# A change to a kernel

A Trainium2 kernel in raw Bass. Each change is traced through the code before it is run; then its result is given, and at the end why.

## The inputs

The reference program's inputs, by name, type and shape:

~~~text
x: float32 [625, 768]
src: int32 [10000]
dst: int32 [10000]
edge_type_34: int32 [10000]
edge_type_8: int32 [10000]
L0_gnn_W1: float32 [8, 768, 768]
L0_gnn_root1: float32 [768, 768]
L0_gnn_b1: float32 [768]
L0_gnn_W2: float32 [8, 768, 768]
L0_gnn_root2: float32 [768, 768]
L0_gnn_b2: float32 [768]
L1_gnn_W_rel: float32 [34, 768, 768]
L1_gnn_W_root: float32 [768, 768]
L1_gnn_b_rgcn: float32 [768]
L1_gnn_W_gcn: float32 [768, 768]
L1_gnn_b_gcn: float32 [768]
L2_gnn_W1: float32 [768, 768]
L2_gnn_a_src1: float32 [8, 96]
L2_gnn_a_dst1: float32 [8, 96]
L2_gnn_b1: float32 [768]
L2_gnn_W2: float32 [768, 768]
L2_gnn_a_src2: float32 [1, 768]
L2_gnn_a_dst2: float32 [1, 768]
L2_gnn_b2: float32 [768]
L3_gnn_W: float32 [64, 64]
L3_gnn_attn_l: float32 [1, 12, 64]
L3_gnn_attn_r: float32 [1, 12, 64]
L3_gnn_W_res: float32 [64, 64]
~~~

## The kernel

This version passes the check below. Parts that the changes do not touch are left out, as marked.

~~~python
from contextlib import ExitStack
import concourse.bass as bass
from concourse import mybir
ALU = mybir.AluOpType
ACT = mybir.ActivationFunctionType
AX = mybir.AxisListType
F32 = mybir.dt.float32
F32R = mybir.dt.float32r
F16 = mybir.dt.float16
I32 = mybir.dt.int32
P = 128
N, D, E = 625, 768, 10000
NG = -(-N // P)
NP = NG * P
LAST = N - (NG - 1) * P
KT = D // P
HALF = D // 2
# ... lines 18 to 21 left out
H2, C2 = 8, 96
# ... lines 23 to 30 left out
GB = 6
# ... lines 32 to 38 left out
CW = NP // 2
EPS = 1e-5
ds = bass.ds
def gnn_kernel(nc, a, out):
    ctx = ExitStack()
    with ctx:
# ... lines 45 to 49 left out
        hT_hi = sb("hT_hi", [P, KT, NP], F32R)
        hT_lo = sb("hT_lo", [P, KT, NP], F32R)
# ... lines 52 to 61 left out
        with nc.sbuf_tensor("arena_head", [P, 1280], F32):
            with nc.sbuf_tensor("mrow", [P, 2, NP], F32R) as mrow:
# ... lines 64 to 66 left out
        arena = sb("arena", [P, 6528 + GB * D])
        cg_hi, cg_lo = (arena_r[:, 4608 + NG * NP * i:4608 + NG * NP * (i + 1)].rearrange("p (g n) -> p g n", g=NG) for i in range(2))
        raw = arena[:, 0:4608].rearrange("p (b k n) -> p b k n", b=2, k=KT)
        ust = arena[:, 4608:6528].rearrange("p (g n) -> p g n", g=NG)
        gat = arena[:, 6528:6528 + GB * D].rearrange("p (b n) -> p b n", b=GB)
        ring = arena[:, 6528 - (RB - GB) * D:6528 + GB * D].rearrange("p (b n) -> p b n", b=RB)
        rowS = arena[:, 0:1280].rearrange("p (b n) -> p b n", b=2)
        zt = arena[:, 2560:5760].rearrange("p (b n) -> p b n", b=NG)
# ... lines 75 to 80 stand in the diff
                pass
        with nc.sbuf_tensor("onehot_r", [P, MB, P], F32R) as onehot_r:
            pass
        onehot = sb("onehot", [P, MB, P])
        late_hi, late_lo = (t[:].rearrange("p k n -> p (k n)")[:, 0:MB * D].rearrange("p (b n) -> p b n", b=MB)
                            for t in (hT_hi, hT_lo))
        def parts_of(ph):
            return (late_hi, late_lo) if ph == 2 else (msg[:, 0], msg[:, 1])
        cl_hi, cl_lo = (t[:].rearrange("p j k n -> p (j k n)")[:, 0:NG * NP].rearrange("p (g n) -> p g n", g=NG) for t in (w_hi, w_lo))
        counts = sb("counts", [P, 2, NG, NP])
# ... lines 91 to 97 left out
        vec = sb("vec", [P, 2, D])
# ... lines 99 to 103 left out
        has, rank, key, urow = (ctw[:, NP * i:NP * (i + 1)] for i in range(4))
        ov_f = ctw[0:1, NP * 4:NP * 4 + 4 * TO * R1].rearrange("p (a b) -> p a b", a=4)
        ov_cmp = gat[0:1].rearrange("p b n -> p (b n)").bitcast(F16)[:, 0:NV * TO * R1].rearrange("p (a b) -> p a b", a=NV)
        hasT = counts[:, 1].rearrange("p g n -> p (g n)")[:, NP * 4 + 4 * TO * R1:NP * 4 + 4 * TO * R1 + NG * R1]
        src_rows = h[:, 0:2 * TC, :]
        hc = [[t[:].rearrange("p k n -> p (k n)")[:, KT * TC * P * i:KT * TC * P * (i + 1)].rearrange("p (k n) -> p k n", k=KT)
               for t in (hT_hi, hT_lo)] for i in range(2)]
        hv_hi, hv_lo = (t[:].rearrange("p k n -> p (k n)")[:, 0:KT * P].rearrange("p (k n) -> p k n", k=KT)
                        for t in (hT_hi, hT_lo))
# ... lines 113 to 173 left out
        ident = sb("ident", [P, P])
        iota = sb("iota", [P, P + 2])
        iota16 = sb("iota16", [P, NP + 1], F16)
# ... lines 177 to 184 left out
        al_all = sb("al", [P, NG * 4 * H3])
# ... lines 186 to 190 left out
        bd = arena[:, 8832:9088].rearrange("p (k n) -> p k n", k=2)
        bd_hi = sb("bd_hi", [P, 2, P], F32R)
        bd_lo = sb("bd_lo", [P, 2, P], F32R)
        sc_f = arena[:, 9600:9600 + SCW]
        bd_sum = arena[:, 9856:9856 + P]
        sc_p = arena[:, 10000:10000 + D]
        w64 = arena[0:64, 9088:9344].rearrange("p (k n) -> p k n", k=2)
        ps = ctx.enter_context(nc.psum_tensor("ps", [P, 8, 512], F32))
        psf = ps[:].rearrange("p b n -> p (b n)")
        U = nc.dram_tensor("U", [R1 * NP, D], F32, kind="Internal").ap()
        UMAIN = R1 * TO * P
        urow_d = nc.dram_tensor("urow_d", [R1 * NP, 1], F32, kind="Internal").ap()
        h_d = nc.dram_tensor("h_d", [NP, D], F32, kind="Internal").ap()
        kinv_d = nc.dram_tensor("kinv_d", [NP, R0 + R1], F32, kind="Internal").ap()
        rows_d = nc.dram_tensor("rows_d", [3, 2 * H3, NP], F32, kind="Internal").ap()
        S = {n: sem(n) for n in (
            "x_dma edges_in nop w64_in consts vec_ok ln_var ln_std ln_h hT_tp hT_hi hT_lo "
            "w_hi w_first w_lo steps evac pool_idx msg_oh msg_hi msg_lo agg_pe acc_out "
            "srt_rs srt_ps srt_rhs srt_mm srt_tab cnt_oh cnt_pe k_inv kinv_st w_pr w_done "
            "key_ok key_tp ov_ok urow_st urow_ok u_zero l_oh l_pe l_ix h_st hc_tp hc_hi hc_lo "
            "v_in v_hi v_lo v_mm v_ev "
            "c_oh c_pe ct_tp ct_cp ct_lo deg_ok deg_sq gcn_y gcn_mm gcn_ev x_ok ln_c ln_cc ct_ln cl_hi "
            "elu_v elu_m elu_e bd_tp bd_ok ft_mm ft_ev chain").split()}
        w_in = [sem("w_in0"), sem("w_in1")]
        v_in = [sem("v_in0"), sem("v_in1")]
        u_st = [sem(f"u_st{g}") for g in range(NG)]
        hc_in = [sem("hc_in0"), sem("hc_in1")]
        vw_in = [[sem(f"vw_in{k}{j}") for j in range(2)] for k in range(2)]
        v_st = [sem(f"v_st{j}") for j in range(2)]
# ... lines 220 to 226 stand in the diff
        Q_C1, Q_C2 = 0, 2 * (R0 + 1)
        Q_L1 = 2 * Q_C2
        Q_GCN = Q_L1 + 2 * (R1 + 1)
        Q_G1, Q_G2 = Q_GCN + 2, Q_GCN + 4
        Q_END = Q_G2 + 2
        Q_REL = Q_L1 + 2
        S_REL = NG * Q_REL
        S_SKIP = 2 * R1 * (NG - TC)
        Q_SPLIT = {Q_G1: Q_G2, Q_G2: Q_END}
        ST_C1, ST_C2, ST_L1 = 0, 2 * R0, 4 * R0
        def terms(b):
            return ps[:, 4 * b:4 * b + 2, 0:NP // 2]
# ... lines 239 to 250 left out
        assert ZN * ZR >= UMAIN - R0 * NP
# ... lines 252 to 259 left out
        def sums(c0, g=None):
            if g is None:
                return ps[:, 0:NG, :] if c0 == 0 else psf[:, 512 * NG:512 * NG + 256 * NG].rearrange("p (g n) -> p g n", g=NG)
            return psf[:, ds(512 * g, 512)] if c0 == 0 else psf[:, ds(512 * NG + 256 * g, 256)]
        @block.sync
        def _(sp):
# ... lines 266 to 276 left out
            def store(it, o, r, hf):
                for g in range(NG):
                    sp.wait_ge(S["evac"], 5 * (o + 2 * it) + g + 3)
                    sp.dma_start(U[ds(r * NP + g * P, P), hf * HALF:(hf + 1) * HALF], ust[:, g, :]).then_inc(u_st[g], 16)
            def phase(Wr, root, o, nr, after):
# ... lines 282 to 296 left out
                if o == Q_C2:
# ... lines 298 to 300 left out
                    sp.dma_start(urow_d.rearrange("(r n) o -> r (n o)", n=NP), urow).then_inc(S["urow_st"], 16)
# ... lines 302 to 309 left out
            def vector(name, v):
                if v >= 2:
                    sp.wait_ge(S["vec_ok"], v - 1)
# ... lines 313 to 317 left out
                sp.dma_start(vec[:, v % 2, :], src.partition_broadcast(P)).then_inc(v_in[v % 2], 16)
# ... lines 319 to 338 left out
            def store_rel(it, j):
                for g in range(TC):
                    sp.wait_ge(S["evac"], S_REL + 2 * TC * it + TC * j + g + 3)
# ... lines 342 to 362 left out
            each_further(sp, n_ov, further_w)
            sp.wait_ge(S["w_lo"], Q_REL + 2 * R1 + 2)
            sp.wait_ge(S["v_lo"], n_ov * 2 + 2)
            for k in range(2):
                load(0, Q_GCN + k, halves(a["L1_gnn_W_gcn"], k))
            vector("L1_gnn_b_gcn", 3)
            for k in range(2):
# ... lines 370 to 387 stand in the diff
                        spread(rows_d[n, ds(2 * it + j + 2, 1), :], j, rowS, s[f"rs{j}"])
                    for j in range(2):
                        sp.wait_ge(s["z_ok"], 5 * (2 * it + j) + 5)
                        spread(rows_d[n, ds(2 * it + j + 2 + H, 1), :], j, rowD, s[f"rd{j}"])
                if H > 1:
                    with sp.Fori(0, H // 2 - 1) as it:
                        pair(it)
# ... lines 395 to 416 left out
        def _(pool):
            pool.memset(x[:, NG - 1, :], 0.0).then_inc(S["consts"], 1)
            pool.memset(ident[:], 0.0).then_inc(S["consts"], 1)
# ... lines 420 to 426 left out
            pool.affine_select(out=ident[:], in_=ident[:], compare_op=ALU.not_equal, fill=1.0, base=0,
# ... lines 428 to 434 left out
            pool.iota(iota16[:], [[1, NP + 1]], base=0, channel_multiplier=0, allow_small_or_imprecise_dtypes=True).then_inc(S["consts"], 1)
            pool.iota(iota128[:], [[P, EC]], base=0, channel_multiplier=0, allow_small_or_imprecise_dtypes=True).then_inc(S["consts"], 1)
            def indices(table, it, j, k):
                pool.tensor_copy(ixb[:, j:j + GB], ix[:, table, ds(GU * it + j, GB)]).then_inc(S["pool_idx"], 1)
                pool.wait_ge(S["pool_idx"], NT // GB * k + 2 * it + j // GB + 1)
                pool.sem_inc(S["nop"], 1)
# ... lines 441 to 471 left out
            for b in range(R1 // 2):
# ... lines 473 to 478 left out
                if b == 0:
                    pool.wait_ge(S["l_ix"], 2)
                    pool.indirect_dma_start(out=h[:, 2 * TC, :], out_offset=None, in_=h_d,
                                            in_offset=bass.IndirectOffsetOnAxis(ap=vidx[:], axis=0)).then_inc(S["v_in"], 16)
# ... lines 483 to 493 left out
            def further_rows(c, k, q):
                with pool.If(c + 1 < n_ov):
                    pool.wait_ge(S["l_ix"], c + 3)
                    pool.sem_inc(S["nop"], 1)
                    pool.indirect_dma_start(out=h[:, 2 * TC, :], out_offset=None, in_=h_d,
                                            in_offset=bass.IndirectOffsetOnAxis(ap=vidx[:], axis=0)).then_inc(S["v_in"], 16)
# ... lines 500 to 503 left out
            for j in range(2):
                pool.wait_ge(v_st[j], n_ov * 16 + 16)
                pool.sem_inc(S["nop"], 1)
            gathers(2)
        @block.scalar
        def _(act):
            cp, rl = ACT.Copy, ACT.Relu
            def split(it, o):
                act.wait_ge(w_in[o % 2], 16 * (it + o // 2 + 1))
                act.wait_ge(S["steps"], 5 * (o + 2 * it) + 5)
                act.activation(w_hi[:, o % 2], raw[:, o % 2], cp).then_inc(S["w_hi"], 1)
            def evac(it, o, g, dst, stored):
# ... lines 516 to 519 left out
                act.activation(dst, ps[:, (o + g) % 2, 0:HALF] if len(dst.shape) == 2 else
                               ps[:, (o + g) % 2, 0:HALF].rearrange("p (h c) -> p h c", h=dst.shape[1]), cp).then_inc(S["evac"], 1)
# ... lines 522 to 524 left out
            def transpose(k, fn):
                for kt in range(KT):
                    act.wait_ge(S["hT_tp"], KT * k + kt + 1)
                    b = 2 * (kt % TB)
                    act.activation(hT_hi[:, kt, :], psf[:, 512 * b:512 * b + NP], fn).then_inc(S["hT_hi"], 1)
# ... lines 530 to 545 left out
            def further_hi(k, q, j):
                act.wait_ge(vw_in[k][j], 16 * q + 16)
                act.activation(w_hi[:, j], raw_v[k][:, j], cp).then_inc(S["v_hi"], 1)
# ... lines 549 to 553 left out
            def relations(o, st):
# ... lines 555 to 560 left out
                def pair(it, last):
                    for rr in range(2):
                        for j in range(2):
                            end = last and rr == 1
                            if not (end and j == 1):
                                act.wait_ge(w_in[1 - j], 16 * (2 * it + rr + j + Q_REL // 2 + 1))
                                act.wait_ge(S["steps"], S_REL + 4 * TC * it + TC * (2 * rr + j) + 10)
                                act.activation(w_hi[:, 1 - j, 0:KT // 2], raw[:, 1 - j, 0:KT // 2], cp).then_inc(S["w_first"], 1)
                                act.activation(w_hi[:, 1 - j, KT // 2:KT], raw[:, 1 - j, KT // 2:KT], cp).then_inc(S["w_hi"], 1)
# ... lines 570 to 573 left out
                            for g in range(TC):
# ... lines 575 to 577 left out
                                act.activation(ust[:, TC * j + g, :], ps[:, g, 0:HALF], cp).then_inc(S["evac"], 1)
                                if last and k < NG:
                                    act.wait_ge(S["ct_tp"], k + 1)
                                    act.activation(CT[:, k, :], psf[:, 2048:2048 + NP], cp).then_inc(S["ct_cp"], 1)
# ... lines 582 to 587 left out
                act.wait_ge(S["evac"], S_REL + 2 * TC * R1 + 2)
# ... lines 589 to 592 left out
                act.sem_inc(S["evac"], S_SKIP)
            def further():
# ... lines 595 to 598 left out
                def tile(c, m, q):
                    r = act.value_load(ov[0:1, 0, ds(c, 1)], min_val=0, max_val=R1 - 1)
                    k = act.value_load(ov[0:1, 1, ds(c, 1)], min_val=0, max_val=TO - 1)
                    for j in range(2):
                        act.wait_ge(S["v_mm"], 2 * c + j + 1)
                        act.wait_ge(v_st[j], 16 * c + 16)
                        act.activation(ust[:, j, :], ps[:, 4 + j, 0:HALF], cp).then_inc(S["v_ev"], 1)
# ... lines 606 to 615 left out
                split(0, Q_GCN)
                act.wait_ge(S["deg_ok"], 1)
                act.activation(std[:], deg[:], ACT.Sqrt).then_inc(S["deg_sq"], 1)
            def messages(ph, t0=0, t1=NT):
                for t in range(t0, t1):
                    if t % TW == TW - 1:
# ... lines 622 to 624 left out
                        act.activation(parts_of(ph)[0][:, t // TW % MB, :], ring[:, n % RB, :], cp,
                                       scale=wgt[:, ph // 2, t:t + 1]).then_inc(S["msg_hi"], 1)
            def messages_root(ph, q):
                messages(ph, 0, ROOT_T)
                split(0, q)
                messages(ph, ROOT_T)
                act.wait_ge(S["evac"], 5 * (q - 2) + 2)
                act.sem_inc(S["evac"], 2 * NG)
            act.wait_ge(S["consts"], 15)
            act.sem_inc(S["evac"], 2)
            for j in range(2):
                act.sem_inc(v_st[j], 16)
            ln(0)
            split(0, 0)
# ... lines 639 to 650 left out
            transpose(3, cp)
            def counts_hi(s):
                act.wait_ge(S["deg_ok"], 2)
                act.activation(cg_hi[:, s, :], CT[:, s, :], cp).then_inc(S["ct_cp"], 1)
            def gcn_hi(k, g):
                act.wait_ge(S["steps"], 5 * (Q_GCN + k) + g + 11)
                act.activation(rg_hi[:, g, k * HALF:(k + 1) * HALF], ps[:, (Q_GCN + k + g) % 2, 0:HALF], cp,
                               scale=dinv[:, g:g + 1]).then_inc(S["gcn_y"], 1)
            split(0, Q_GCN + 1)
            for k in range(2):
                for g in range(NG):
                    if k == 0:
# ... lines 663 to 673 stand in the diff
            act.wait_ge(S["ln_c"], 1)
            act.activation(CT, CT, ACT.Ln).then_inc(S["ln_cc"], 1)
            dense(Q_G1, lambda g, k: R[:, g, 0:H2 * (C2 + 1)].rearrange("p (h c) -> p h c", c=C2 + 1)[:, 4 * k:4 * k + 4, 0:C2])
            def logs(n, ts=range(NG)):
                for t in ts:
                    act.activation(cl_hi[:, t, :], CT[:, t, :], cp).then_inc(S["cl_hi"], 1)
            def rows(n):
                H, s = HEADS[n][0], A[n]
                act.wait_ge(s["row_tp"], 1)
                act.activation(alT[0:2 * H, :], psf[0:2 * H, 1024:1024 + NP], cp).then_inc(s["row_cp"], 1)
            def head_rows(n, it, j, part):
                s = A[n]
                hd = 2 * it + j
                act.wait_ge(s["row_tp"], 2 * hd + part + 2 + (n == 2))
                c = slice(512 * part, min(512 * (part + 1), NP))
                act.activation(mrow[0:2, j, c], ps[0:2, 7, 0:c.stop - c.start], cp).then_inc(s["row_cp"], 1)
            def tiles_(n, out_tile):
                H, s = HEADS[n][0], A[n]
                def z(it, i):
# ... lines 693 to 696 left out
                    act.activation(zt[:, t, :], rowD[:, j % 2, :], rl,
                                   bias=AL[n][:, t, 3, ds(2 * it + j, 1)], scale=0.8).then_inc(s["z_ok"], 1)
                def e(it, i):
                    act.wait_ge(s["l_ok"], 10 * it + i + 1)
                    if H > 1:
                        act.wait_ge(s["o_mm"], 10 * it + i + 1)
                    act.activation(out_tile(i % 2, i % NG), zt[:, i % NG, :], ACT.Exp,
                                   bias=AL[n][:, i % NG, 2, ds(2 * it + i // NG, 1)]).then_inc(s["p_ok"], 1)
                def heads(it, m, last):
                    for i in range(m):
# ... lines 707 to 712 left out
                        if H > 1 and i == 2 and not first:
# ... lines 714 to 718 left out
                if H == 1:
                    heads(0, NG, True)
                else:
                    heads(0, 2 * NG, False)
                    with act.Fori(1, H // 2 - 1) as it:
                        heads(it, 2 * NG, False)
# ... lines 725 to 734 stand in the diff
                c = slice(k * HALF, (k + 1) * HALF)
                act.activation(R[:, :, c], R[:, :, c], ACT.Exp).then_inc(S["elu_e"], 1)
            split(0, Q_G2)
            transpose(5, cp)
            dense(Q_G2, lambda g, k: R[:, g, k * HALF:(k + 1) * HALF])
            def spread(row, bank, done, k):
                act.wait_ge(A[1]["row_st"], k)
                act.activation(row[:, 0, :].rearrange("p (b n) -> p b n", b=2), ps[:, bank:bank + 2, 0:CW], cp).then_inc(done, 16)
            logs(1, range(3))
            rows(1)
# ... lines 745 to 750 left out
            tiles_(1, lambda b, t: h[:, t, 0:NP])
            ln(3)
            transpose(6, rl)
            act.wait_ge(A[2]["row_tp"], 1)
            act.activation(alT[0:2 * H3, 0:CW], ps[0:2 * H3, 3, 0:CW], cp)
            act.activation(alT[0:2 * H3, CW:NP], ps[0:2 * H3, 7, 0:CW], cp).then_inc(A[2]["row_cp"], 1)
            for g in range(NG):
                act.wait_ge(S["ft_mm"], g + 1)
                src = psf[:, 512 * FT_BANK[g % 2]:512 * (FT_BANK[g % 2] + 3)].rearrange("p (t k n) -> p t k n", t=KT, k=2)
                act.activation(R[:, g, :].rearrange("p (t h c) -> p t h c", t=KT, c=C3 + 1)[:, :, :, 0:C3],
                               src[:, :, 0, :].rearrange("p t (h c) -> p t h c", c=C3), cp).then_inc(S["ft_ev"], 1)
                act.activation(h[:, g, :].rearrange("p (t n) -> p t n", t=KT), src[:, :, 1, :], cp).then_inc(S["ft_ev"], 1)
# ... lines 763 to 767 left out
        def _(dve):
            n_chain = [0]
            def link(ins):
                n_chain[0] += 1
                ins.then_inc(S["chain"], 1)
                dve.wait_ge(S["chain"], n_chain[0])
# ... lines 774 to 777 left out
            def ln(i, groups=range(NG)):
                for g in groups:
# ... lines 780 to 787 left out
                for g in range(NG):
                    dve.tensor_scalar(h[:, g, :], x[:, g, :], mv[:, g, 0:1], rstd[:, g:g + 1],
                                      ALU.subtract, ALU.mult).then_inc(S["ln_h"], 1)
            def transpose(k, relu):
                for kt in range(KT):
                    dve.wait_ge(S["hT_hi"], KT * k + kt + 1)
                    b = 2 * (kt % TB)
                    src, hi = psf[:, 512 * b:512 * b + NP], hT_hi[:, kt, :].bitcast(F32)
                    if relu:
                        dve.scalar_tensor_tensor(hT_lo[:, kt, :], src, 0.0, hi, ALU.max, ALU.subtract).then_inc(S["hT_lo"], 1)
                    else:
                        dve.tensor_tensor(hT_lo[:, kt, :], src, hi, ALU.subtract).then_inc(S["hT_lo"], 1)
            def split(it, o):
                dve.wait_ge(S["w_hi"], o + 2 * it + 1)
                dve.tensor_tensor(w_lo[:, o % 2], raw[:, o % 2], w_hi[:, o % 2].bitcast(F32), ALU.subtract).then_inc(S["w_lo"], 1)
            def sort(between):
# ... lines 804 to 836 left out
                for s in range(EC // RC):
# ... lines 838 to 848 left out
                    dve.tensor_tensor(val_hi[0:EP, b], oh_hi[0:EP].unsqueeze(2).to_broadcast([EP, RC, 4, NT]),
                                      vals[:, c0:c0 + RC, :].unsqueeze(3).to_broadcast([EP, RC, 4, NT]), ALU.mult).then_inc(S["srt_rhs"], 1)
# ... lines 851 to 879 left out
            def weigh(it, j):
# ... lines 881 to 883 left out
                dve.tensor_tensor(kg, kg, oh_r[:, t, :], ALU.mult).then_inc(S["w_pr"], 1)
                dve.wait_ge(S["w_pr"], 2 * it + j + 1)
                dve.tensor_reduce(wgt[:, 0, t], kg[:, :, 0:R0], AX.X, ALU.add)
                dve.tensor_reduce(wgt[:, 1, t], kg[:, :, R0:R0 + R1], AX.X, ALU.add).then_inc(S["w_done"], 1)
# ... lines 888 to 898 left out
            def messages(ph, t0=0, t1=NT):
                hi, lo = parts_of(ph)
                def low(t):
# ... lines 902 to 904 left out
                    dve.scalar_tensor_tensor(lo[:, b, :], ring[:, (NT * ph + t) % RB, :], wgt[:, ph // 2, t:t + 1],
                                             hi[:, b, :].bitcast(F32), ALU.mult, ALU.subtract).then_inc(S["msg_lo"], 1)
                for t in range(t0, t1):
# ... lines 908 to 912 left out
                    else:
                        dve.tensor_scalar(onehot[:, b, :], iota[:, 1:P + 1], tab[:, 1, t:t + 1], wgt[:, ph // 2, t:t + 1],
                                          ALU.is_equal, ALU.mult).then_inc(S["msg_oh"], 1)
# ... lines 916 to 923 left out
            def sources():
# ... lines 925 to 933 left out
                dve.sem_inc(S["key_ok"], 1)
# ... lines 935 to 962 left out
            def bias(o, v, j):
                if j == 0:
                    dve.wait_ge(v_in[v % 2], 16 * (v // 2 + 1))
                dve.wait_ge(S["evac"], 5 * (o + j + 1) + 2)
# ... lines 967 to 985 left out
            def relations(o, v, stride, side):
# ... lines 987 to 995 left out
                bias(o, v, 1).then_inc(S["vec_ok"], 1)
                dve.wait_ge(S["vec_ok"], v + 1)
# ... lines 998 to 1031 left out
            def further():
# ... lines 1033 to 1044 left out
                dve.sem_inc(S["deg_ok"], 1)
            def head_weights():
# ... lines 1047 to 1054 left out
                dve.sem_inc(S["bd_ok"], 1)
            def phase(o, nr, v, stride=0, side=None):
# ... lines 1057 to 1112 left out
                if side:
                    dve.wait_ge(v_in[v % 2], 16 * (v // 2 + 1))
                    dve.tensor_tensor(x[:], x[:], vec[:, v % 2, :].unsqueeze(1).to_broadcast([P, NG, D]), ALU.add).then_inc(S["vec_ok"], 1)
                    dve.wait_ge(S["vec_ok"], v + 1)
# ... lines 1117 to 1119 left out
            def sums_out(ph):
# ... lines 1121 to 1123 left out
                if ph == 0:
                    dve.wait_ge(v_in[0], 16)
# ... lines 1126 to 1135 left out
                if ph == 0:
                    dve.wait_ge(S["acc_out"], 1)
                    dve.sem_inc(S["vec_ok"], 1)
            dve.wait_ge(S["consts"], 15)
            dve.sem_inc(S["w_lo"], 2)
            dve.sem_inc(S["w_done"], 2)
            dve.sem_inc(S["hc_lo"], 1)
            dve.sem_inc(S["v_lo"], 2)
# ... lines 1144 to 1165 left out
            split(0, Q_GCN + 1)
            def own_edge(op):
                for g in range(NG):
                    d = CT[:, g, P * g:P * (g + 1)]
                    ins = dve.tensor_tensor(d, d, ident[:], op)
                link(ins)
            own_edge(ALU.add)
            dve.sem_inc(S["deg_ok"], 1)
            dve.wait_ge(v_in[1], 32)
            for k in range(2):
                for g in range(NG):
                    cols = slice(k * HALF, (k + 1) * HALF)
                    dve.wait_ge(S["gcn_y"], NG * k + g + 1)
                    dve.scalar_tensor_tensor(rg_lo[:, g, cols], ps[:, (Q_GCN + k + g) % 2, 0:HALF], dinv[:, g:g + 1],
                                             rg_hi[:, g, cols].bitcast(F32), ALU.mult, ALU.subtract).then_inc(S["evac"], 1)
# ... lines 1181 to 1183 left out
                    else:
                        ins = dve.tensor_tensor(x[:, g, :], x[:, g, :], vec[:, 1, :], ALU.add)
            ins.then_inc(S["vec_ok"], 1)
            dve.wait_ge(S["vec_ok"], 4)
            own_edge(ALU.subtract)
            split(0, Q_G1)
            for i in range(2 * NG):
                c, j = i // NG, i % NG
                cols = slice(c * HALF, (c + 1) * HALF)
# ... lines 1193 to 1196 left out
                dve.scalar_tensor_tensor(x[:, j, cols], ps[:, 2 + i % GA, 0:HALF], dinv[:, j:j + 1], x[:, j, cols],
                                         ALU.mult, ALU.add).then_inc(S["gcn_ev"], 1)
                if i == NG - 1:
                    dve.tensor_scalar(C, C, 0.0, NEG, ALU.is_equal, ALU.mult)
            dve.wait_ge(S["gcn_ev"], 2 * NG)
            ln(2, (NG - 1,))
            transpose(4, True)
            dve.wait_ge(S["hT_tp"], 5 * KT)
            link(dve.tensor_scalar(h[:, :, 0:NP], CT, 0.0, NEG, ALU.is_equal, ALU.mult))
            dve.tensor_scalar(CT, CT, 1.0, None, ALU.max).then_inc(S["ln_c"], 1)
            split(0, Q_G1 + 1)
            dve.wait_ge(S["ln_cc"], 1)
            dve.tensor_tensor(CT, CT, h[:, :, 0:NP], ALU.add).then_inc(S["ct_ln"], 1)
# ... lines 1210 to 1234 stand in the diff
                    ins = dve.tensor_tensor(cl_lo[:, t, :], CT[:, t, :], cl_hi[:, t, :].bitcast(F32), ALU.subtract)
                if NG - 1 in ts:
                    ins.then_inc(A[n]["cl_ok"], 1)
            def maximum(n, it, j, groups):
                s = A[n]
                hd = 2 * it + j
                first = isinstance(it, int) and it == 0
                m = mz[:, j, :].unsqueeze(2)
                d = AL[n][:, :, 1, ds(hd, 1)]
                for g in groups:
                    if g == 0:
                        dve.wait_ge(s[f"rs{j}"], 16 * it + 16)
                        if not first or j:
                            dve.wait_ge(s["mx"], 8 * hd)
                    if g >= 3:
                        dve.wait_ge(s["mx"], 8 * hd + g - 2)
                    dve.sem_inc(S["nop"], 1)
                    dve.tensor_tensor_reduce(mx_scr[g % 3], rowS[:, j, :], C[:, g, :], 1.0, -3.0e38, ALU.add, ALU.max,
                                             mxt[:, j, g:g + 1]).then_inc(s["mx"], 1)
                if NG - 1 in groups:
                    dve.wait_ge(s["mx"], 8 * hd + 5)
                    dve.tensor_tensor(m, mxt[:, j, :].unsqueeze(2), d, ALU.add).then_inc(s["mx"], 1)
                    dve.wait_ge(s["mx"], 8 * hd + 6)
                    dve.scalar_tensor_tensor(m, m, 0.2, m, ALU.mult, ALU.max).then_inc(s["mx"], 1)
                    if not first:
                        dve.wait_ge(s["row_tp"], 2 * hd - 1 + (n == 2))
                    dve.wait_ge(s["mx"], 8 * hd + 7)
                    dve.sem_inc(S["nop"], 1)
                    dve.scalar_tensor_tensor(mpart[:, j, :, 0:1], d, 0.2, m, ALU.mult, ALU.subtract)
                    dve.scalar_tensor_tensor(mcol[:, j, :].unsqueeze(2), d, 0.2, m, ALU.mult, ALU.subtract).then_inc(s["mx"], 1)
                    dve.wait_ge(s["mx"], 8 * hd + 8)
                    dve.tensor_tensor(mpart[:, j, :, 1:2], mcol[:, j, :].unsqueeze(2), mpart[:, j, :, 0:1].bitcast(F32),
                                      ALU.subtract).then_inc(s["mx_ok"], 1)
# ... lines 1268 to 1275 left out
            def head_out(n, it, j, put, steps):
                H, c = HEADS[n]
# ... lines 1278 to 1282 left out
                dve.tensor_scalar(rz[:, j, :].unsqueeze(2), o[:, :, c:c + 1], 1e-16, None, ALU.add if n == 0 else ALU.max).then_inc(s["o_r"], 1)
                dve.wait_ge(s["o_r"], base + 1)
                dve.reciprocal(rz[:, j, :], rz[:, j, :]).then_inc(s["o_r"], 1)
                dve.wait_ge(s["o_r"], base + 2)
                put(hd, o[:, :, 0:c], rz[:, j, :].unsqueeze(2).to_broadcast([P, NG, c]), s, base)
            def all_heads(n, put, steps, beside=None):
                H = HEADS[n][0]
                def pair(it, first, last):
                    for i in range(2 * NG):
                        logits(n, it, i)
                        if i % NG < 3 and not last:
                            maximum(n, it + 1, i // NG, ((0, 1), (2, 3), (4,))[i % NG])
                        if i == 3 and not first:
                            head_out(n, it - 1, 1, put, steps)
# ... lines 1297 to 1303 stand in the diff
                pair(H // 2 - 1, False, True)
                if beside:
                    beside()
                head_out(n, H // 2 - 1, 1, put, steps)
            dve.tensor_copy(ident_r[:], ident[:])
            dve.tensor_scalar(ones_r[:], ident[:], 0.0, 1.0, ALU.mult, ALU.add)
# ... lines 1310 to 1316 stand in the diff
                    dve.wait_ge(v_in[0], 64)
                dve.wait_ge(A[0]["o_ev"], H2 // 2 * (k + 1) + 2)
                dve.sem_inc(S["nop"], 1)
                link(dve.tensor_tensor(h[:, :, c], h[:, :, c], vec[:, 0, c].unsqueeze(1).to_broadcast([P, NG, HALF]), ALU.add))
                dve.tensor_scalar(R[:, :, c], h[:, :, c], 0.0, None, ALU.min).then_inc(S["elu_m"], 1)
                dve.wait_ge(S["elu_m"], k + 1)
                link(dve.tensor_scalar(h[:, :, c], h[:, :, c], 0.0, None, ALU.max))
            def elu(k):
                c = slice(k * HALF, (k + 1) * HALF)
# ... lines 1326 to 1328 left out
            all_heads(0, lambda hd, o, r, s, base: dve.tensor_tensor(h[:, :, ds(hd * C2, C2)], o, r, ALU.mult).then_inc(s["o_ev"], 1), 2,
                      lambda: elu_parts(0))
            elu_parts(1)
            dve.sem_inc(S["vec_ok"], 1)
# ... lines 1333 to 1337 left out
            split(0, Q_G2)
            split(0, Q_G2 + 1)
            dve.wait_ge(S["w_lo"], Q_G2 + 4)
            dve.memset(mrow[:].bitcast(F32), 0.0)
            for k in range(2):
                dve.wait_ge(v_in[(7 + k) % 2], 16 * ((7 + k) // 2 + 1))
            first = n_chain[0]
            for i in range(4 * NG):
                c, g, k = i // (2 * NG), i // 2 % NG, i % 2
                cols = slice(c * HALF, (c + 1) * HALF)
                if k == 0:
                    dve.wait_ge(S["evac"], 5 * (Q_G2 + c) + g + 3)
                if i >= 4:
                    dve.wait_ge(S["chain"], first + i - 3)
                dve.sem_inc(S["nop"], 1)
                n_chain[0] += 1
                dve.tensor_tensor_reduce(arena[:, 2560 + HALF * (i % 4):2560 + HALF * (i % 4 + 1)], R[:, g, cols], vec[:, (7 + k) % 2, cols], 1.0,
                                         AL[1][:, g, 2 + k, :] if c else 0.0, ALU.mult, ALU.add,
                                         AL[1][:, g, k if c else 2 + k, :]).then_inc(S["chain"], 1)
            dve.wait_ge(S["chain"], n_chain[0])
            dve.sem_inc(A[1]["al_ok"], 1)
            dve.sem_inc(S["vec_ok"], 2)
            for k, slope in ((2, 0.2), (3, 0.8)):
                ins = dve.tensor_scalar(AL[1][:, :, k, :], AL[1][:, :, 0, :], slope, None, ALU.mult)
            link(ins)
            logs(1, range(4))
            maximum(1, 0, 0, range(NG))
# ... lines 1365 to 1367 left out
            dve.wait_ge(v_in[1], 80)
            link(dve.tensor_tensor(x[:], x[:], vec[:, 1, :].unsqueeze(1).to_broadcast([P, NG, D]), ALU.add))
            dve.sem_inc(S["vec_ok"], 1)
            def score_weights():
                link(dve.tensor_tensor(bd_sum, bd_hi[:, 0].bitcast(F32), bd_lo[:, 0].bitcast(F32), ALU.add))
                link(dve.memset(sc_f, 0.0))
                for k in range(2):
                    dve.wait_ge(v_in[k], 16 * 6)
# ... lines 1376 to 1381 left out
                dve.sem_inc(A[2]["al_ok"], 1)
# ... lines 1383 to 1400 left out
            dve.wait_ge(A[2]["row_tp"], 2)
# ... lines 1402 to 1405 left out
            dve.sem_inc(A[2]["al_ok"], 1)
            def residual(hd, o, r, s, base):
                t = kinv[:]
                cols = ds(hd * C3, C3)
                dve.tensor_tensor(t, o, r, ALU.mult).then_inc(s["o_r"], 1)
                dve.wait_ge(s["o_r"], base + 3)
                dve.tensor_tensor(t, t, h[:, :, cols], ALU.add).then_inc(s["o_r"], 1)
                dve.wait_ge(s["o_r"], base + 4)
# ... lines 1414 to 1416 left out
            dve.sem_inc(S["x_ok"], 1)
        @block.tensor
        def _(pe):
            def transpose(k, half_done=None):
                for kt in range(KT):
                    b = 2 * (kt % TB)
                    if k == 3 and kt == 2:
                        pe.wait_ge(S["acc_out"], 6)
                    if half_done is not None and kt % (KT // 2) == 0:
                        pe.wait_ge(half_done, kt // (KT // 2) + 1)
                    if kt >= TB:
                        pe.wait_ge(S["hT_lo"], KT * k + kt - TB + 1)
                    for g in range(NG):
                        ins = pe.transpose(psf[:, 512 * b + P * g:512 * b + P * (g + 1)], h[:, g, P * kt:P * (kt + 1)], ident[:])
                    ins.then_inc(S["hT_tp"], 1)
            def step(it, o, g):
                s = 5 * (o + 2 * it) + g
                if g == 0:
                    pe.wait_ge(S["w_lo"], o + 2 * it + 3)
                pe.wait_ge(S["evac"], s + 1)
                acc = ps[:, (o + g) % 2, 0:HALF]
                product(acc, (hT_hi, hT_lo), o % 2, slice(P * g, P * (g + 1))).then_inc(S["steps"], 1)
# ... lines 1439 to 1464 left out
            def messages(ph, q, i):
                def root(j, g):
                    if g == 0:
                        pe.wait_ge(S["w_lo"], q - 2 + j + 3)
                    rows = slice(P * g, P * (g + 1))
# ... lines 1470 to 1476 left out
                pe.wait_ge(S["evac"], 5 * (q if ph == 2 else q - 2) + 2)
# ... lines 1478 to 1582 left out
            def keys():
# ... lines 1584 to 1587 left out
                pe.transpose(ps[0:1, 3, R1 * NG:R1 * (NG + 1)], rank[:, NP - 1:NP], ident[0:R1, 0:R1]).then_inc(S["key_tp"], 1)
# ... lines 1589 to 1609 left out
            def further_turned(c):
                pe.wait_ge(S["v_in"], 16 * c + 16)
# ... lines 1612 to 1616 left out
            def relations(stride, side):
# ... lines 1618 to 1643 left out
                def pair(it, sides, last=False):
                    for rr in range(2):
                        for j in range(2):
                            for g in range(TC):
# ... lines 1648 to 1652 left out
                                pe.wait_ge(S["evac"], S_REL + 4 * TC * it + k + 1)
                                product(ps[:, g, 0:HALF], hc[rr], j, slice(P * g, P * (g + 1))).then_inc(S["steps"], 1)
# ... lines 1655 to 1670 left out
                pe.wait_ge(S["evac"], S_REL + 2 * TC * R1 + 2)
                pe.sem_inc(S["steps"], S_SKIP)
            def further():
                pe.wait_ge(S["ct_cp"], NG)
                n_ov = pe.value_load(ov[0:1, 0, NV:NV + 1], min_val=0, max_val=NV)
                def tile(c, m, q):
                    pe.wait_ge(S["hc_lo"], 3 * R1 + 2 * c + 3)
                    for j in range(2):
# ... lines 1679 to 1681 left out
                        product(ps[:, 4 + j, 0:HALF], (hv_hi, hv_lo), j, slice(0, P)).then_inc(S["v_mm"], 1)
# ... lines 1683 to 1687 left out
            pe.sem_inc(S["l_pe"], 2)
            pe.sem_inc(S["hc_tp"], 6)
            pe.sem_inc(S["v_ev"], 2)
            pe.sem_inc(S["steps"], 10)
            pe.sem_inc(S["c_pe"], 2)
            pe.sem_inc(S["agg_pe"], RB)
# ... lines 1694 to 1696 left out
            pe.wait_ge(S["hT_lo"], KT)
# ... lines 1698 to 1701 left out
            pe.wait_ge(S["hT_lo"], 2 * KT)
# ... lines 1703 to 1708 left out
            pe.wait_ge(S["hT_lo"], 3 * KT)
# ... lines 1710 to 1715 left out
            pe.wait_ge(S["hT_lo"], 4 * KT)
            for k in range(2):
                for g in range(NG):
                    step(0, Q_GCN + k, g)
            for i in range(2 * NG):
                c, j = i // NG, i % NG
                if j == 0:
                    pe.wait_ge(S["evac"], 5 * (Q_GCN + c + 1) + 2)
# ... lines 1724 to 1726 left out
                for s in range(NG):
                    if i == 0:
                        pe.wait_ge(S["ct_lo"], s + 1)
                    for l, r in ((cg_hi, rg_hi), (cg_hi, rg_lo), (cg_lo, rg_hi)):
                        ins = pe.matmul(ps[:, 2 + i % GA, 0:HALF], l[:, s, P * j:P * (j + 1)], r[:, s, c * HALF:(c + 1) * HALF],
                                        start=(n == 0), stop=(n == 3 * NG - 1))
                        n += 1
# ... lines 1734 to 1743 stand in the diff
                for g in range(NG):
# ... lines 1745 to 1750 stand in the diff
                pe.wait_ge(s["mx_ok"], hd + 1)
                for g in range(4 * part, min(4 * (part + 1), NG)):
                    ins = pe.transpose(ps[0:2, 7, P * (g % 4):P * (g % 4 + 1)], mpart[:, hd % 2, g, :].bitcast(F32), ident[:])
                ins.then_inc(s["row_tp"], 1)
            def log_terms(n, it, i):
                s = A[n]
                j, t = i // NG, i % NG
                if t == 0:
                    pe.wait_ge(s["row_cp"], 2 * (2 * it + j) + 3)
                if not (isinstance(it, int) and it == 0 and i < 2):
                    pe.wait_ge(s["l_ok"], 10 * it + i - 1)
                for m, (l, r) in enumerate(((ident_r, cl_hi[:, t]), (ident_r, cl_lo[:, t]), (ones_r, mrow[:, j]))):
                    for b in range(2):
                        ins = pe.matmul(terms(i % 2)[:, b, :], l[:], r[:, NP // 2 * b:NP // 2 * (b + 1)], start=(m == 0), stop=(m == 2), skip_group_check=True)
# ... lines 1765 to 1770 left out
            def tiles_(n):
                H, c = HEADS[n]
                s = A[n]
                for m in ("o_mm", "o_ev"):
                    pe.sem_inc(s[m], 2)
                first_terms(n)
                for hd in range(H):
                    for t in range(NG):
                        k = NG * hd + t
                        if k + 2 < NG * H:
# ... lines 1781 to 1786 left out
                        for g in range(NG):
                            ins = pe.matmul(ps[:, 2 + hd % 2, (c + 1) * g:(c + 1) * (g + 1)], pt[:, k % 2, P * g:P * (g + 1)],
                                            R[:, t, (c + 1) * hd:(c + 1) * (hd + 1)], start=False, stop=(t == NG - 1), skip_group_check=True)
                        ins.then_inc(s["o_mm"], 1)
                        if t == 1 and hd and hd + 1 < H:
                            head_rows(n, hd + 1, 1)
                        if t == 2 and hd + 2 < H:
# ... lines 1794 to 1803 stand in the diff
            for k in range(2):
                for g in range(NG):
                    step(0, Q_G2 + k, g)
            rows(1)
            pe.wait_ge(A[1]["row_cp"], 1)
            for k, bank in ((0, 6), (1, 2)):
                for b in range(2):
                    ins = pe.matmul(ps[:, bank + b, 0:CW], ident[0:2, k:k + 1].to_broadcast([2, P]), alT[0:2, CW * b:CW * (b + 1)],
                                    start=True, stop=True)
                ins.then_inc(A[1]["row_st"], 1)
# ... lines 1814 to 1828 left out
            def score_rows():
                pe.wait_ge(A[2]["al_ok"], 1)
                for b in range(2):
                    n = 0
                    for kt in range(KT):
                        for l, r in ((sc_hi, hT_hi), (sc_lo, hT_hi), (sc_hi, hT_lo)):
# ... lines 1835 to 1837 left out
                ins.then_inc(A[2]["row_tp"], 1)
            def score_columns():
                pe.wait_ge(A[2]["row_cp"], 1)
                for g in range(NG):
                    ins = pe.transpose(ps[:, 7, 2 * H3 * g:2 * H3 * (g + 1)], alT[0:2 * H3, P * g:P * (g + 1)], ident[0:2 * H3, 0:2 * H3])
                ins.then_inc(A[2]["row_tp"], 1)
            pe.wait_ge(S["ln_h"], 4 * NG)
            transpose(6)
            pe.wait_ge(S["hT_lo"], 7 * KT)
            pe.wait_ge(S["bd_ok"], 1)
            score_rows()
            for g in range(NG):
# ... lines 1850 to 1853 left out
                rows_ = slice(P * g, P * (g + 1))
# ... lines 1855 to 1859 left out
            pe.wait_ge(A[2]["al_ok"], 2)
# ... lines 1861 to 1872 left out
    for name, value in inputs.items():
# ... lines 1874 to 1880 left out
~~~

## The check

Each version is built for the chip and then run in the instruction-level simulator with its race detector on. The run must end, and the outputs must be finite and agree with the reference within bounds. A version can fail by a data race, a semaphore race, a deadlock, NaN or inf, wrong values, a read of memory that it has not written, or a refusal by the build. The simulator fills memory that was never written with NaN and refuses most reads of bytes that still belong to an earlier tile. The race detector takes semaphore waits and drains, with what follows from them, as order. Queue order serves between TensorE's matmuls and transposes, except in the row-tile case below; on another engine it does not order a compute instruction's write after an earlier compute instruction's read, whatever the distance. It also counts as data races, when nothing orders them, two engines on one PSUM bank and 32-partition quadrant, reads included; two matmuls from different row tiles of one tiling mode into one bank and quadrant; and two Pool instructions in which different Q7 cores both read or both write the same 16 partitions, the cores being counted from each operand's start partition. A wait on an engine's compute instruction covers its earlier compute instructions. Most reads of SBUF or PSUM bytes last written under another tensor's name are refused, padding included.

## Change 1, to the kernel above

~~~diff
--- before.py
+++ after.py
@@ -75,6 +75,8 @@
         pt = arena[:, 5760:7040].rearrange("p (b n) -> p b n", b=2)
         alT = arena[0:2 * H3, 7680:8320]
         rowD = arena[:, 8320:9600].rearrange("p (b n) -> p b n", b=2)
+        def rows_half(k):
+            return arena[0:2 * H2, 5760:6400] if k else alT[0:2 * H2, :]
         mx_scr = [arena[:, o:o + NP] for o in (7040, 9600, 10240)]
         with nc.sbuf_tensor("ident_r", [P, P], F32R) as ident_r:
             with nc.sbuf_tensor("ones_r", [P, P], F32R) as ones_r:
@@ -220,7 +222,7 @@
         k_in = [sem("k_in0"), sem("k_in1")]
         g_in = [sem(f"g_in{b}") for b in range(RB)]
         A = [{m: sem(f"{m}_{n}") for m in ("al_ok row_tp row_cp row_st rs0 rd0 mx mx_ok cl_ok c_ok z_ok l_ok p_ok o_mm o_ev"
-                                           + (" rs1 rd1 o_r" if n != 1 else "")).split()} for n in range(3)]
+                                           + (" rs1 rd1 o_r" if n != 1 else "") + (" row_tb row_cb" if n == 0 else "")).split()} for n in range(3)]
         FT_BANK = (4, 0)
         HEADS = ((H2, C2), (1, D), (H3, C3))
         AL = [al_all[:, 0:NG * 4 * H].rearrange("p (g k h) -> p g k h", g=NG, k=4) for H, _ in HEADS]
@@ -370,18 +372,30 @@
                 load(0, Q_G1 + k, halves(a["L2_gnn_W1"], k))
             def spread(row, j, buf, done):
                 sp.dma_start(buf[:, j, :], row.rearrange("o n -> (o n)").partition_broadcast(P)).then_inc(done, 16)
+            def store_half(k):
+                for i in range(2):
+                    r = slice(H2 * i + H2 // 2 * k, H2 * i + H2 // 2 * (k + 1))
+                    sp.dma_start(rows_d[0, r, :], rows_half(k)[r, :]).then_inc(A[0]["row_st"], 16)
             def attention(n, v, bias):
                 H, s = HEADS[n][0], A[n]
                 if H > 1:
                     sp.wait_ge(s["row_cp"], 1)
-                    sp.dma_start(rows_d[n, 0:2 * H, :], alT[0:2 * H, :]).then_inc(s["row_st"], 16)
-                    sp.wait_ge(s["row_st"], 16)
+                    if n == 0:
+                        store_half(0)
+                        sp.wait_ge(s["row_st"], 32)
+                    else:
+                        sp.dma_start(rows_d[n, 0:2 * H, :], alT[0:2 * H, :]).then_inc(s["row_st"], 16)
+                        sp.wait_ge(s["row_st"], 16)
                     for j in range(2):
                         spread(rows_d[n, j:j + 1, :], j, rowS, s[f"rs{j}"])
                     for j in range(2):
                         spread(rows_d[n, H + j:H + j + 1, :], j, rowD, s[f"rd{j}"])
                 if bias is not None:
                     vector(bias, v)
+                if n == 0:
+                    sp.wait_ge(s["row_cb"], 1)
+                    store_half(1)
+                    sp.wait_ge(s["row_st"], 64)
                 def pair(it):
                     for j in range(2):
                         sp.wait_ge(s["row_cp"], 2 * (2 * it + j) + 2)
@@ -663,11 +677,16 @@
                         counts_hi(g)
                     gcn_hi(k, g)
             split(0, Q_G1)
+            def row_half(k):
+                act.wait_ge(A[0]["row_tp"] if k == 0 else A[0]["row_tb"], 1)
+                act.activation(rows_half(k), psf[0:2 * H2, 1024:1024 + NP], cp).then_inc(A[0]["row_cb" if k else "row_cp"], 1)
             def dense(q, dst):
                 for k in range(2):
                     if q + k + 1 < Q_SPLIT[q]:
                         split(0, q + k + 1)
                     for g in range(NG):
+                        if q == Q_G1 and k and g == 2:
+                            row_half(0)
                         evac(0, q + k, g, dst(g, k), None)
             ln(2)
             transpose(4, rl)
@@ -725,10 +744,11 @@
                     heads(H // 2 - 1, 2 * NG, True)
             act.wait_ge(S["ct_ln"], 1)
             logs(0)
-            rows(0)
             for j in range(2):
                 for part in range(2):
                     head_rows(0, 0, j, part)
+            row_half(1)
+            act.wait_ge(A[0]["row_st"], 64)
             tiles_(0, lambda b, t: pt[:, b, :])
             for k in range(2):
                 act.wait_ge(S["elu_m"], k + 1)
@@ -1210,25 +1230,23 @@
             def heads_of(n, g):
                 H, c = HEADS[n]
                 return R[:, g, 0:H * (c + 1)].rearrange("p (h c) -> p h c", c=c + 1) if H > 1 else R[:, g, 0:c].unsqueeze(1)
-            def scores(n, v, parts):
-                H, c = HEADS[n]
-                for k in range(2):
-                    dve.wait_ge(v_in[(v + k) % 2], 16 * ((v + k) // 2 + 1))
-                for g, h0, h1, done, value in parts:
-                    dve.wait_ge(done, value)
-                    t = [arena[:, 2560 + 1280 * k:2560 + 1280 * k + (h1 - h0) * c].rearrange("p (h c) -> p h c", c=c) for k in range(2)]
-                    for k in range(2):
-                        ins = dve.tensor_tensor(t[k], heads_of(n, g)[:, h0:h1, 0:c],
-                                                vec[:, (v + k) % 2, h0 * c:h1 * c].rearrange("p (h c) -> p h c", c=c), ALU.mult)
+            def scores(k, groups):
+                h0, h1 = H2 // 2 * k, H2 // 2 * (k + 1)
+                for g in groups:
+                    dve.wait_ge(S["evac"], 5 * (Q_G1 + k) + g + 3)
+                    t = [arena[:, 2560 + 1280 * i:2560 + 1280 * i + HALF].rearrange("p (h c) -> p h c", c=C2) for i in range(2)]
+                    for i in range(2):
+                        ins = dve.tensor_tensor(t[i], heads_of(0, g)[:, h0:h1, 0:C2],
+                                                vec[:, i, k * HALF:(k + 1) * HALF].rearrange("p (h c) -> p h c", c=C2), ALU.mult)
                     link(ins)
-                    for k in range(2):
-                        ins = dve.tensor_reduce(AL[n][:, g, k, h0:h1], t[k], AX.X, ALU.add)
+                    for i in range(2):
+                        ins = dve.tensor_reduce(AL[0][:, g, i, h0:h1], t[i], AX.X, ALU.add)
                     link(ins)
-                dve.sem_inc(A[n]["al_ok"], 1)
-                dve.sem_inc(S["vec_ok"], 2)
-                for k, slope in ((2, 0.2), (3, 0.8)):
-                    ins = dve.tensor_scalar(AL[n][:, :, k, :], AL[n][:, :, 0, :], slope, None, ALU.mult)
-                link(ins)
+                if NG - 1 in groups:
+                    dve.sem_inc(A[0]["al_ok"], 1)
+                    for i, slope in ((2, 0.2), (3, 0.8)):
+                        ins = dve.tensor_scalar(AL[0][:, :, i, h0:h1], AL[0][:, :, 0, h0:h1], slope, None, ALU.mult)
+                    link(ins)
             def logs(n, ts=range(NG)):
                 for t in ts:
                     dve.wait_ge(S["cl_hi"], NG * n + t + 1)
@@ -1297,7 +1315,8 @@
                         if i == NG + 3:
                             head_out(n, it, 0, put, steps)
                 for j in range(2):
-                    maximum(n, 0, j, range(NG))
+                    if n:
+                        maximum(n, 0, j, range(NG))
                 pair(0, True, False)
                 with dve.Fori(1, H // 2 - 1) as it:
                     pair(it, False, False)
@@ -1310,7 +1329,15 @@
             dve.memset(R[:, :, 0:H2 * (C2 + 1)].rearrange("p g (h c) -> p g h c", c=C2 + 1)[:, :, :, C2:C2 + 1], 1.0).then_inc(S["bd_ok"], 1)
             dve.wait_ge(S["w_lo"], Q_G1 + 4)
             dve.memset(mrow[:].bitcast(F32), 0.0)
-            scores(0, 4, [(g, H2 // 2 * k, H2 // 2 * (k + 1), S["evac"], 5 * (Q_G1 + k) + g + 3) for k in range(2) for g in range(NG)])
+            link(dve.memset(AL[0][:, :, 0:2, H2 // 2:H2], 0.0))
+            for i in range(2):
+                dve.wait_ge(v_in[i], 48)
+            scores(0, range(NG))
+            scores(1, range(2))
+            for j in range(2):
+                maximum(0, 0, j, range(NG))
+            scores(1, range(2, NG))
+            dve.sem_inc(S["vec_ok"], 2)
             def elu_parts(k):
                 c = slice(k * HALF, (k + 1) * HALF)
                 if k == 0:
@@ -1734,10 +1761,12 @@
                 ins.then_inc(S["gcn_mm"], 1)
             pe.wait_ge(S["ln_h"], 3 * NG)
             transpose(4)
-            pe.wait_ge(S["hT_lo"], 5 * KT)
-            for k in range(2):
+            def row_half(k):
+                pe.wait_ge(A[0]["al_ok"], k + 1)
                 for g in range(NG):
-                    step(0, Q_G1 + k, g)
+                    ins = pe.transpose(psf[0:2 * H2, 1024 + P * g:1024 + P * (g + 1)],
+                                       AL[0][:, g, 0:2, :].rearrange("p k h -> p (k h)"), ident[:])
+                ins.then_inc(A[0]["row_tb" if k else "row_tp"], 1)
             def rows(n):
                 H, s = HEADS[n][0], A[n]
                 pe.wait_ge(s["al_ok"], 1)
@@ -1745,6 +1774,12 @@
                     ins = pe.transpose(psf[0:2 * H, 1024 + P * g:1024 + P * (g + 1)],
                                        AL[n][:, g, 0:2, :].rearrange("p k h -> p (k h)"), ident[:])
                 ins.then_inc(s["row_tp"], 1)
+            pe.wait_ge(S["hT_lo"], 5 * KT)
+            for k in range(2):
+                for g in range(NG):
+                    if k and g == 2:
+                        row_half(0)
+                    step(0, Q_G1 + k, g)
             def head_rows(n, hd, part):
                 s = A[n]
                 pe.wait_ge(s["row_cp"], 2 * hd + part + 1)
@@ -1794,10 +1829,11 @@
                             head_rows(n, hd + 2, 0)
             for n in range(3):
                 pe.sem_inc(A[n]["p_ok"], 10)
-            rows(0)
             for j in range(2):
                 for part in range(2):
                     head_rows(0, j, part)
+            row_half(1)
+            pe.wait_ge(A[0]["row_cb"], 1)
             tiles_(0)
             transpose(5, S["elu_v"])
             pe.wait_ge(S["hT_lo"], 6 * KT)
~~~

### Trace

1. The diff in order.
 - `rows_half(k)`: half 0 is `alT` (arena 7680:8320, 16 partitions), half 1 is arena 5760:6400.
 - Semaphores `row_tb` and `row_cb` for n = 0.
 - SP: `store_half(k)` sends rows 0:4 and 8:12, then 4:8 and 12:16, of `rows_d[0]`, with `row_st` reaching 32, then 64.
 - ACT: `row_half(0)` inside `dense(Q_G1)` at k=1, g=2; `row_half(1)` after the first four `head_rows`, plus a `row_st` wait.
 - DVE: `scores(k, groups)` in halves, with `al_ok` raised once per half. The `AL[0]` upper heads are zeroed, and `maximum(0, 0, j)` moves between `scores(1, range(2))` and `scores(1, range(2, NG))`.
 - PE: `row_half(0)` before step k=1, g=2; `row_half(1)` after the four `head_rows`. Both write PSUM banks 2 and 3, partitions 0:16.

2. PSUM banks. `psf[0:16, 1024:1664]` covers bank 2 fully and 128 columns of bank 3. The G1 steps use `(o + g) % 2`, so banks 0 and 1. Could `transpose(4)` or the GCN sums still hold banks 2 or 3? PE waits `hT_lo >= 5 * KT` before the steps, which covers the DVE readers of transpose 4 and, through `hT_hi`, the ACT readers. DVE also waits `gcn_ev >= 2 * NG` before that transpose. For half 1, PE has waited `row_cp >= 2*hd+part+1` in `head_rows`, so ACT's read of half 0 is over. Closed.

3. Possible cycle around half 0. PE issues k=1 steps g=0 and g=1, then waits `al_ok >= 1`. DVE raises it after `scores(0, range(NG))`, whose last wait is `evac >= 5*Q_G1 + 7`, the k=0, g=4 evacuation. ACT performs that before k=1. ACT then evacuates k=1, g=0 and 1, and waits `row_tp >= 1`. No cycle. DVE `scores(1, range(2))` needs `evac` 5*(Q_G1+1)+3 and +4, both posted before ACT's `row_half(0)`. `maximum` needs `rs0` and `rs1`, which follow `row_cp` 1 and `row_st` 32. It closes without deadlock.

4. Contents of the first transpose. `AL[0][:, g, 0:2, :]` is 16 adjacent floats per group: i=0 heads 0..7, then i=1 heads 0..7. With only heads 0:4 scored, would 4:8 be NaN? `link(dve.memset(AL[0][:, :, 0:2, H2 // 2:H2], 0.0))` fills them before `al_ok`. The values stored, rows 0:4 and 8:12, are the right ones: head h sits in row h and row 8+h. Closed for values.

5. The same 16 floats are read while the next half starts. Which line orders PE's read of heads 4:8 before DVE's new writes to them? DVE runs:
 - `dve.sem_inc(A[0]["al_ok"], 1)`, making it 1, which releases PE's five transposes;
 - the slope `tensor_scalar` pair into columns 2 and 3, then `link`;
 - `scores(1, range(2))`: for g=0, `dve.wait_ge(S["evac"], 5 * (Q_G1 + 1) + 0 + 3)`, two products, `link`, then `dve.tensor_reduce(AL[0][:, g, i, h0:h1], ...)` with h0:h1 = 4:8.
 For g=0 the PE read covers floats 0:8 and 8:16 of the group, and the DVE writes land on floats 4:8 and 12:16. The bytes overlap, and g=1 repeats this.

6. Can the `evac` wait carry the order? That count comes from ACT's evacuation of k=1, g=0, which follows PE's step k=1, g=0. PE's queue is step g=0, step g=1, `row_half(0)`, step g=2. The evacuations of g=0 and g=1 need `steps` counts posted before the transposes are issued, so neither implies that a transpose has read anything. `link` waits on `chain`, which counts DVE instructions only. `scores` has no wait on `row_tp`, `row_cp` or `rs`. The first DVE wait descending from `row_tp` is `rs0 >= 16` in `maximum`, which comes after `scores(1, range(2))`. The overview page of the Trainium skill states that engines run in parallel and synchronise only through semaphores. The read and the overwrite in groups 0 and 1 are therefore unordered.

7. Does this alter values? Rows 4:8 and 12:16 of half 0 are not stored, so a mixed read there would stay invisible at the output. The race detector works on ordering, and the transposes do read those bytes, so harmlessness does not excuse it. Groups 2..4 are written after `maximum`, whose `rs0` wait descends from `row_tp` 1 through `row_cp` and the DMAs. Those are ordered.

8. SP stores. `row_st` reaches 32 from two DMAs with full increments before the spreads. It next reaches 64 after `row_cb`, and `rows_d` rows 2 to 7 and 10 to 15 are loaded in `pair` after that wait. Each wait is for the full total of all issued stores, so a partial DMA increment cannot meet it. Closed.

9. Arena reuse. Half 1 sits in arena 5760:6400, which belongs to `pt`. ACT writes `pt` in `tiles_(0)` only after `act.wait_ge(A[0]["row_st"], 64)`, so the store has read it. `mx_scr` slots 7040:7680, 9600:10240 and 10240:10880 miss `alT` (7680:8320) and `rowD` (8320:9600). `rowS` at 0:1280 lies in `raw[0]`; it is filled after `row_cp`, which follows DVE's `w_lo >= Q_G1 + 4`. The score scratch at 2560:2944 and 3840:4224 overlaps `zt`. ACT's `zt` writes come after `row_tb`, hence after `al_ok` 2 and the last scores. Closed.

10. Second half. PE's `row_half(1)` waits `al_ok >= 2`, after all second-half reduces have been linked. `vec_ok` is raised by 2 after both halves, so the vector buffers cannot be overwritten early, and the `v_in` waits of 48 equal the former 16*(4//2+1). No further fault.

11. Weighing. The forecast is a data race on `AL[0]`, heads 4:8 of groups 0 and 1: PE's `row_half(0)` transposes read them while DVE's `scores(1, range(2))` reduces overwrite them. The missing order does not depend on timing. Deadlock, NaN and wrong values each closed above.

Verdict before the run: it fails with a data race (chance of passing: 6 in 100).

### Result

The version failed with a data race.

~~~text
RaceCondition: Single-core race (core 0)
WRITE(al) without proper synchronization with prior op READ(al) which is PE instruction #9135, but this WRITE is only synchronized with PE instructions through #9116.
Prior Instruction I-21852 :  PE Matmult wait:S[al_ok_0]>=1 out=[dt.float32@ps_set+1024:[[4096, 16], [1, 128]]] in=[dt.float32@ident_set:[[128, 128], [1, 128]], dt.float32@al_set:[[240, 128], [1, 16]]] start_tensor_calc=True stop_tensor_calc=True is_transpose=True tile_size=(128, 32) tile_position=(0, 0) 
Current Instruction I-7755 : DVE TensorReduce wait:S[chain]>=76 out=[dt.float32@al_set+4:[[240, 128], [1, 4]]] in=[dt.float32@arena_set+2560:[[11136, 128], [96, 4], [1, 96]]] op=AluOpType.add axis=AxisListType.X 
~~~

## Trying a fix

Steps 5 and 6 found this. PE Matmult, waiting `al_ok_0`>=1, is a `row_half(0)` transpose reading 16 floats of `al`; the DVE TensorReduce writes four floats from `al`+4, group 0. DVE is synchronized with PE only through #9116, not #9135.

~~~diff
--- before.py
+++ after.py
@@ -1334,4 +1334,5 @@
                 dve.wait_ge(v_in[i], 48)
             scores(0, range(NG))
+            dve.wait_ge(A[0]["row_tp"], 1)
             scores(1, range(2))
             for j in range(2):
~~~

`row_tp` reaches 1 on the last of the five transposes, so every second-half reduce now follows all of them. Its increment needs only `al_ok` 1, raised earlier by DVE, and steps fed by evacuations that ACT makes before its own wait, so no cycle forms. Half 1 counts on `row_tb`, leaving the `row_tp` totals alone. The risk is a second fault hidden behind this one, such as an early arena reuse by the moved `maximum`. Chance of passing: 88 in 100.

The patched version passed the check.

The pass confirms in the simulator that the missing order was PE's transposes before DVE's second-half reduces, and no hidden second fault showed; the patched version was not run on a chip. The wait cures the race and keeps the split. It gives up a little overlap: the group 0 product pair, which writes only scratch and does not touch `AL[0]`, now also follows the transposes. No other place needs mending by the printed lines.

## Why change 1 failed

The deciding rule comes from the stated check, and the Trainium skill's overview likewise orders engines only by semaphores: a write needs a wait that descends from the earlier read on another engine. In the passing kernel `al_ok` rose once, after every score, so `rows(0)` had no later score write to meet.

On a chip the race looks harmless (not run): a disturbed value reaches only rows 4:8 or 12:16 of half 0, and `store_half(0)` sends rows 0:4 and 8:12. The final values are transposed again after `al_ok` 2.

The trace in hindsight. The forecast was right. Steps 5 and 6 decided it: the overlap of floats 4:8 and 12:16, then the finding that neither `evac` nor `chain` descends from the transposes. The message shows one member of that overlap; the group 1 and i=1 pairs follow from the same lines. Step 7 rightly separated the harmless rows from the detector's objection. Recounted: `evac` +7, +3 and +4, `row_st` 32 and 64, `v_in` 48 and the arena ranges agree with the code. The patched version's pass supports the closures on stores, arena reuse and the second half, in the simulator only. It supports step 3 too: the patch leaves both `row_half(0)` calls in place and only adds a wait, and the run still ended.

To carry over. When a single compute-then-transpose is split into halves that share one operand range, check that the second half's writes to bytes the first transpose reads are ordered after that read, by a direct wait or by a chain of waits, even where its output rows for those bytes are thrown away. A wait counting only earlier PE steps or the writer's own chain does not give that order.
